# A change to a kernel

A Trainium2 kernel in raw Bass. Each change is traced through the code before it is run; then its result is given, and at the end why.

## The inputs

From the reference program:

~~~python
kernel_name = 'mk_adaln_d1_jaxref_r8_888ff4'
~~~

The reference program's inputs, by name, type and shape:

~~~text
L0_attn_x: float32 [1, 2048, 256]
L0_attn_rms_w: float32 [256]
L0_attn_wq: float32 [256, 256]
L0_attn_wk: float32 [256, 64]
L0_attn_wv: float32 [256, 64]
L0_attn_wo: float32 [256, 256]
L0_ffn_gate_weight: float32 [16, 256]
L0_ffn_e_score_correction_bias: float32 [16]
L0_ffn_gate_w: float32 [16, 128, 256]
L0_ffn_up_w: float32 [16, 128, 256]
L0_ffn_down_w: float32 [16, 256, 128]
L0_ffn_sh_gate_w: float32 [256, 256]
L0_ffn_sh_up_w: float32 [256, 256]
L0_ffn_sh_down_w: float32 [256, 256]
L0_c: float32 [1, 256]
L0_wmod: float32 [256, 1536]
~~~

## The kernel

This version passes the check below. Parts that the changes do not touch are left out, as marked.

~~~python
from contextlib import ExitStack
import concourse.bass as bass
from concourse import mybir
F32 = mybir.dt.float32
F32R = mybir.dt.float32r
BF16 = mybir.dt.bfloat16
ALU = mybir.AluOpType
ACT = mybir.ActivationFunctionType
AX = mybir.AxisListType
P = 128
S = 2048
D = 256
KD = D // P
NH, NKV, HD = 16, 4, 16
WINDOW = 64
NQK = NH + NKV
QKV = (NH + 2 * NKV) * HD
NT = S // P
KEYS = P + WINDOW
BLK = 64
NPAIR = NH // 2
SLOT = 64
NE, TOPK, NGRP, TOPG, EPG = 16, 4, 4, 2, 4
ROUTED_SCALE = 2.5
F = 128
NF = NE + 2
CH = 512
NC = S // CH
TPC = CH // P
GU = KD * 2 * F
WCOLS = NF * GU + NF * D
WCH = WCOLS // NT
DOWN0 = NF * GU
NEG = -3.0e38
SCALE = HD ** -0.5
LN_EPS, RMS_EPS = 1e-5, 1e-6
C_ID, C_COS, C_SIN, C_TRI, C_NHALF = 0, P, P + NT * HD, P + 2 * NT * HD, P + 2 * NT * HD + 16
NCF = C_NHALF + 1
B_ID, B_MQ, B_MQ0, B_MT, B_MT0, B_SEL = 0, P, P + KEYS, P + 2 * KEYS, P + 2 * KEYS + BLK, P + 2 * KEYS + 2 * BLK
NCB = B_SEL + NE
BK_T, BK_PROJ, BK_S, BK_PV, BK_RING = 0, 1, 2, 3, 4
USES = "Q0 Q1 K2 T0 T1 M0 M1 T2 M2 M3 T3 M4 M5 M6 M7".split()
TR_USE = [USES.index(u) for u in ("Q0", "Q1", "K2")]
MAX_USE = [USES.index(f"M{i}") for i in range(NPAIR)]
T_USE = [USES.index(f"T{i}") for i in range(4)]
class Tile:
    def __init__(self, m, d):
        self.m, self.d, self.par = m, d, d % 2
    def __add__(self, k):
        return Tile(self.m, self.d + k)
    def times(self, per, extra=0):
        return self.m * (2 * per) + (per * self.d + extra)
    def half(self, per, extra=0):
        return self.m * per + (per * (self.d // 2) + extra)
    def static(self):
        return isinstance(self.m, int)
    def index(self):
        return self.times(1)
def bc(ap, at, n):
    dims = [list(x) for x in ap.ap]
    dims.insert(at, [0, n])
    return bass.AP(ap.tensor, ap.offset, dims)
def build(nc, x, wqkv, wo, rms_w, gate_weight, bias, wbig, c, wmod, cf, cb, out):
    x1_dram = nc.dram_tensor("x1_scratch", (S, D), F32, kind="Internal").ap()
    with ExitStack() as ctx:
        def sb(name, shape, dt=F32):
            return ctx.enter_context(nc.sbuf_tensor(name, shape, dt))
        def sem(name):
            return ctx.enter_context(nc.semaphore(name))
        banks = [ctx.enter_context(nc.psum_tensor(f"bank{i}", [P, 512], F32)) for i in range(8)]
        w_hi = sb("w_hi", [P, WCOLS], F32R)
        w_lo = sb("w_lo", [P, WCOLS], F32R)
        w_stage = sb("w_stage", [P, WCH])
        wqkv_s = sb("wqkv_s", [P, KD, QKV])
        wo_s = sb("wo_s", [P, KD, D])
        gw_s = sb("gw_s", [P, KD, NE])
# ... lines 77 to 84 left out
        h2_hi = sb("h2_hi", [P, KD, S], F32R)
        h2_lo = sb("h2_lo", [P, KD, S], F32R)
        xs = sb("xs", [P, 4, D])
        x1_o = sb("x1_o", [P, 2, D])
        scratch = sb("scratch", [P, 3072])
        qt = sb("qt", [P, 2, NPAIR, P], F32R)
        kt = sb("kt", [P, 2, NKV, KEYS], F32R)
        qs = sb("qs", [P, NH, SLOT])
        ks = sb("ks", [P, 2 * NKV, SLOT])
        xv = sb("xv", [P, 2 * KD * KEYS + 4 * NKV * (HD + 1)])
        xnt = xv[:, 0:2 * KD * KEYS].rearrange("p (s k t) -> p s k t", s=2, k=KD)
        vv = xv[:, 2 * KD * KEYS:].rearrange("p (s w g d) -> p s w g d", s=2, w=2, g=NKV)
        rt = sb("rt", [P, 7, D])
        logits = sb("logits", [P, NT, NE])
        wt = xv[:, 0:S // 2].bitcast(BF16)
        stat = sb("stat", [P, 2, 6])
        mv = sb("mv", [P, 2, 2])
        tiny = sb("tiny", [P, 9])
        mx = sb("mx", [P, 2, NPAIR])
        ms = sb("ms", [P, 2, 2, NPAIR])
        cb_stage = rt[:, 0:3, :].rearrange("p a b -> p (a b)")[:, 0:NCB]
        rden = sb("rden", [P, NH])
        gtmp = w_stage[:, 0:NT * 28]
        ident = cf_s[:, C_ID:C_ID + P]
        identb = cb_s[:, B_ID:B_ID + P]
        pt = [scratch[:, 512 * i:512 * i + 512] for i in range(2)]
        rope_a = scratch[:, 1024:1344]
        rope_b = scratch[:, 1344:1664]
        rope_o = scratch[:, 1664:1984]
        mt = sb("mt", [4 * NPAIR, P], F32R)
        z, h, xn, attn, attnt, z2, h32 = (rt[:, i, :] for i in range(7))
        xa = [xs[:, 0, :], xs[:, 1, :]]
# ... lines 117 to 125 left out
        s_modp = sem("mod_product")
        s_ones = sem("fixed_parts_written")
        s_xa = [sem("xa_loaded0"), sem("xa_loaded1")]
        s_xb = [sem("xb_loaded0"), sem("xb_loaded1")]
# ... lines 130 to 138 left out
        s_rrms = sem("h_rrms")
        s_xn = sem("xn_ready")
        s_xtr = sem("xn_transposed")
        s_xnt = sem("xnt_ready")
        s_proj = sem("projected")
        s_v = sem("v_ready")
        s_ra = sem("rope_products")
        s_ro = sem("rope_done")
        s_qkhi = sem("qk_high")
        s_qklo = sem("qk_low")
        s_qktr = sem("qk_transposed")
        s_qkt = sem("qkt_ready")
        s_sc = sem("scores_for_max")
# ... lines 152 to 200 left out
        BK_G, BK_U, BK_Y, BK_WB, BK_YT = 0, 2, 4, 6, 6
        sl = [scratch[:, 0:512], scratch[:, 512:1024]]
        aa = [scratch[:, 1024:1536], scratch[:, 1536:2048]]
        wsl = scratch[:, 2048:2560]
        a_hi = [qt[:, 0, 4 * i:4 * i + 4, :].rearrange("p a b -> p (a b)") for i in range(2)]
        a_lo = [qt[:, 1, 4 * i:4 * i + 4, :].rearrange("p a b -> p (a b)") for i in range(2)]
        yt = qs[:].rearrange("p a b -> p (a b)").rearrange("p (k t) -> p k t", k=KD)
        def ytok(pr):
            return x1_o[:, :, :] if pr == 0 else vtok
        vtok = scratch[:, 2560:3072].rearrange("p (t d) -> p t d", t=2)
        sq_junk = scratch[:, 2048:2304]
        ks2 = bass.AP(ks[:].tensor, ks[:].offset, [list(ks[:].ap[0]), [2 * SLOT, NKV], [2 * HD, 4], [1, HD]]).bitcast(F32R)
        k4 = ks[:].rearrange("p (g r) d -> p g r d", r=2)
        SETUP_STEPS = 19
        block = ctx.enter_context(nc.Block())
        LAST = 4
        def turns(eng, body):
            for j in range(LAST):
                body(Tile(0, j), j)
            with eng.Fori(LAST // 2, NT // 2) as m:
                for k in range(2):
                    body(Tile(m, k), None)
            for j in range(NT, NT + LAST):
                body(Tile(0, j), j)
        def live(j, lag):
            return j is None or 0 <= j - lag < NT
        def after(j, lag, back=1):
            return j is None or j - lag - back >= 0
        def ring(u):
            return banks[BK_RING + u % 4]
        @block.sync
        def _(sp):
            sp.dma_start(cf_s[:], cf).then_inc(s_const, 16)
            sp.dma_start(cb_stage, cb).then_inc(s_const, 16)
            sp.dma_start(silu_c[:, 0, :], c).then_inc(s_const, 16)
            sp.dma_start(xa[0], x[0:P, :]).then_inc(s_xa[0], 16)
            for k in range(KD):
                sp.dma_start(wmod_s[:, k, :], wmod[P * k:P * (k + 1), :]).then_inc(s_wmod, 16)
            sp.dma_start(wqkv_s[:], wqkv.rearrange("(k p) n -> p k n", p=P)).then_inc(s_small, 16)
            sp.dma_start(wo_s[:], wo.rearrange("(k p) n -> p k n", p=P)).then_inc(s_small, 16)
            sp.dma_start(gw_s[:], gate_weight.rearrange("(k p) n -> p k n", p=P)).then_inc(s_small, 16)
            sp.dma_start(rms_s[:], rms_w).then_inc(s_small, 16)
            sp.dma_start(bias_s[:], bc(bias.rearrange("(o n) -> o n", o=1)[0, :], 0, P)).then_inc(s_small, 16)
            def body(t, j):
                if live(j, 0) and j != 0:
                    if after(j, 0, 2):
                        sp.wait_ge(s_z, t.times(1, -1))
                    sp.dma_start(xa[t.par], x[bass.ds(t.times(P), P), :]).then_inc(s_xa[t.par], 16)
                n = t + (-4)
                if live(j, 4):
                    sp.wait_ge(s_x1, n.times(1, 1))
                    sp.dma_start(x1_dram[bass.ds(n.times(P), P), :], x1_o[:, n.par, :]).then_inc(s_x1s[n.par], 16)
                if live(j, 0):
                    if after(j, 0):
                        sp.wait_ge(s_wlo, t.times(1))
                    sp.dma_start(w_stage[:], wbig[bass.ds(t.index(), 1), :, :].rearrange("o p n -> (o p) n")).then_inc(s_wl, 16)
                n = t + (-2)
                if live(j, 2):
                    if after(j, 2, 2):
                        sp.wait_ge(s_x1, n.times(1, -1))
                    sp.dma_start(xb[n.par], x[bass.ds(n.times(P), P), :]).then_inc(s_xb[n.par], 16)
                    sp.wait_ge(s_mt, n.times(1, 1))
                    for hf in range(2):
                        for part in range(2):
                            r = (2 * hf + part) * NPAIR
                            row = 64 * hf + 3 * HD + part
                            sp.dma_start(qt[row:row + 1, n.par, :, :].bitcast(F32), mt[r:r + NPAIR, :].bitcast(F32)).then_inc(s_md, 16)
            turns(sp, body)
            for par in range(2):
                sp.wait_ge(s_x1s[par], 16 * NT // 2)
            for pr in range(2):
                sp.sem_inc(s_out[pr], 16)
            with sp.Fori(0, NC) as ci:
                sp.wait_ge(s_fin, ci * 2 + 2)
                sp.dma_start(xs[:], x1_dram[bass.ds(ci * CH, CH), :].rearrange("(t p) d -> p t d", p=P)).then_inc(s_x1l, 16)
                for pr in range(2):
                    sp.wait_ge(s_fin, ci * 2 + (pr + 3))
                    sp.dma_start(out[bass.ds(ci * CH + 2 * P * pr, 2 * P), :].rearrange("(t p) d -> p t d", p=P),
                                 ytok(pr)).then_inc(s_out[pr], 16)
            for pr in range(2):
                sp.wait_ge(s_out[pr], 16 * NC + 16)
        @block.gpsimd
        def _(pool):
            g = nc.gpsimd
            pool.wait_ge(s_const, 48)
            def body(t, j):
# ... lines 287 to 303 left out
                if live(j, 1):
                    pool.wait_ge(s_qkhi, n.times(2, 2))
                    o = rope_o.rearrange("p (n d) -> p n d", d=HD)
                    if after(j, 1):
                        pool.wait_ge(s_qktr, n.times(3))
                    g.tensor_tensor(qs[:, :, 2 * HD:3 * HD].bitcast(F32R), o[:, 0:NH, :], qs[:, :, 0:HD], ALU.subtract).then_inc(s_qklo, 1)
                    g.tensor_tensor(k4[:, :, :, HD:2 * HD].bitcast(F32R), bc(o[:, NH:NQK, :], 2, 2), k4[:, :, :, 0:HD], ALU.subtract).then_inc(s_qklo, 1)
                if live(j, 0):
                    pool.wait_ge(s_msq, t.times(1, 1))
                    g.tensor_tensor(rrms, msq, nhalf, ALU.pow).then_inc(s_rrms, 1)
                    pool.wait_ge(s_whi, t.times(1, 1))
                    pool.wait_ge(s_const, 48)
                    at = t.times(WCH)
                    g.tensor_tensor(w_lo[:, bass.ds(at, WCH)], w_stage[:], w_hi[:, bass.ds(at, WCH)].bitcast(F32), ALU.subtract).then_inc(s_wlo, 1)
            turns(pool, body)
        @block.vector
        def _(dve):
            v = nc.vector
            step = [0]
            def chain(ins, sem_=s_su):
                step[0] += 1
                ins.then_inc(sem_, 1)
                dve.wait_ge(sem_, step[0])
            v.memset(qs[:], 0.0).then_inc(s_ones, 1)
            v.memset(ks[:], 0.0).then_inc(s_ones, 1)
            v.memset(kt[:, 0, :, 0:WINDOW].bitcast(F32), 0.0).then_inc(s_ones, 1)
            v.memset(xnt[:, 0, :, 0:WINDOW], 0.0).then_inc(s_ones, 1)
            v.memset(vv, 1.0).then_inc(s_ones, 1)
            dve.wait_ge(s_ones, 5)
            v.memset(ks[:, :, 3 * HD:3 * HD + 2], -1.0).then_inc(s_ones, 1)
            dve.wait_ge(s_const, 48)
            v.tensor_copy(cb_s[:], cb_stage).then_inc(s_ones, 1)
            dve.wait_ge(s_su_act, 1)
            chain(v.tensor_scalar(silu_c[:, 2, :], silu_c[:, 1, :], 1.0, None, ALU.add))
            chain(v.reciprocal(silu_c[:, 3, :], silu_c[:, 2, :]))
            chain(v.tensor_tensor(silu_c[:, 1, :], silu_c[:, 0, :], silu_c[:, 3, :], ALU.mult))
            chain(v.tensor_copy(c_wide[:], bc(silu_c[:, 1, :], 2, P)))
            dve.wait_ge(s_modp, 1)
            chain(v.tensor_copy(mod_rows[:, 0, :], banks[4][:, 0:D]))
# ... lines 343 to 345 left out
            def gate(g, mag, sgn, to):
                chain(v.tensor_copy(sgn, g))
                chain(v.scalar_tensor_tensor(mag, sgn, -1.0, sgn, ALU.mult, ALU.max))
                chain(v.tensor_scalar(mag, mag, 0.25, None, ALU.max))
                chain(v.tensor_scalar(sgn, g, 0.0, 2.0, ALU.is_ge, ALU.mult))
                return v.scalar_tensor_tensor(to, sgn, -1.0, mag, ALU.add, ALU.mult)
            chain(gate(banks[5][:, 0:D], attn, attnt, z2))
            chain(gate(mod_cols[:, 4:6], tiny[:, 0:2], tiny[:, 2:4], mod_cols[:, 4:6]))
            dve.wait_ge(s_small, 80)
            chain(v.tensor_tensor(wo_s[:], wo_s[:], bc(z2, 1, KD), ALU.mult))
            for k in range(KD):
                ins = v.tensor_scalar(wqkv_s[:, k, :], wqkv_s[:, k, :], rms_s[:, k:k + 1], None, ALU.mult)
                ins.then_inc(s_ones, 1)
            assert step[0] == SETUP_STEPS, step[0]
            def maxima(t, parts):
                for q in parts:
                    a, hf = q // 2, q % 2
                    dve.wait_ge(s_sc, t.times(8, q + 1))
                    v.tensor_reduce(mx[:, hf, 2 * a:2 * a + 2],
                                    ring(MAX_USE[q])[:, 0:2 * KEYS].rearrange("p (h k) -> p h k", h=2),
                                    AX.X, ALU.max).then_inc(s_mxr, 1)
            def body(t, j):
                n = t + (-4)
                if live(j, 4):
                    dve.wait_ge(s_wo, n.times(1, 1))
                    dve.wait_ge(s_xb[n.par], n.half(16, 16))
                    if after(j, 4, 2):
                        dve.wait_ge(s_x1s[n.par], n.half(16))
                    v.tensor_tensor(x1_o[:, n.par, :], banks[BK_PV][:, 0:D], xb[n.par], ALU.add).then_inc(s_x1, 1)
                    dve.wait_ge(s_x1, n.times(1, 1))
                    v.bn_stats(stat[:, 1, :], x1_o[:, n.par, :]).then_inc(s_st2, 1)
                if live(j, 0):
                    dve.wait_ge(s_xa[t.par], t.half(16, 16))
                    v.bn_stats(stat[:, 0, :], xa[t.par]).then_inc(s_st, 1)
                if live(j, 4):
                    dve.wait_ge(s_st2, n.times(1, 1))
# ... lines 382 to 398 left out
                if live(j, 0):
                    dve.wait_ge(s_rstd, t.times(1, 1))
                    if after(j, 0):
                        dve.wait_ge(s_h, t.times(1))
                    v.tensor_scalar(z, xa[t.par], mv[:, 0, 0:1], rstd, ALU.subtract, ALU.mult).then_inc(s_z, 1)
                if live(j, 4):
                    dve.wait_ge(s_rstd2, n.times(1, 1))
                    if after(j, 4):
                        dve.wait_ge(s_z2tr, n.times(1))
                    v.tensor_scalar(z2, x1_o[:, n.par, :], mv[:, 1, 0:1], rstd2, ALU.subtract, ALU.mult).then_inc(s_z2, 1)
                if live(j, 2):
                    maxima(c_, range(2, 4))
# ... lines 411 to 421 left out
                if live(j, 1):
                    dve.wait_ge(s_ra, n.times(2, 2))
                    if after(j, 1):
                        dve.wait_ge(s_qklo, n.times(2))
                    v.tensor_tensor(rope_o, rope_a, rope_b, ALU.add).then_inc(s_ro, 1)
                if live(j, 2):
# ... lines 428 to 440 left out
                if live(j, 2):
# ... lines 442 to 446 left out
                    dve.wait_ge(s_ms, c_.times(2, 1))
                    v.tensor_tensor(ms[:, :, 1, :].bitcast(F32R), mx[:], ms[:, :, 0, :], ALU.subtract).then_inc(s_ms, 1)
                if live(j, 0):
                    dve.wait_ge(s_rrms, t.times(1, 1))
# ... lines 451 to 459 left out
                if live(j, 3):
# ... lines 461 to 466 left out
                    v.tensor_tensor(attn.rearrange("p (h d) -> p h d", h=NH), pv[:, :, 0:HD],
                                    bc(rden[:], 2, HD), ALU.mult).then_inc(s_at, 1)
                if live(j, 4):
                    dve.wait_ge(s_lg, n.times(1, 1))
                    v.tensor_scalar(logits[:, bass.ds(n.index(), 1), :].rearrange("p o e -> p (o e)"),
                                    banks[BK_S][:, 0:NE], 1.0, None, ALU.mult).then_inc(s_lgr, 1)
                    dve.wait_ge(s_h2hi, n.times(1, 1))
                    v.tensor_tensor(h2_lo[:, :, at], h3, h2_hi[:, :, at].bitcast(F32), ALU.subtract).then_inc(s_h2lo, 1)
            turns(dve, body)
            E3 = lambda a: a.rearrange("p (t e) -> p t e", e=NE)
# ... lines 477 to 479 left out
            def link(ins):
                chain(ins, s_r)
# ... lines 482 to 529 left out
            routing_steps.append(step[0])
            v.memset(xv[:, 0:S // 2], 0.0).then_inc(s_wt, 1)
            dve.wait_ge(s_wt, 1)
            for i in range(2):
                dve.wait_ge(s_wtr, i + 1)
                v.tensor_copy(wt[0:48, 1024 * i:1024 * (i + 1)], banks[7][0:48, :].bitcast(BF16)).then_inc(s_wt, 1)
            def act_(ci, i):
                nn = ci * NF + i
                dve.wait_ge(s_u, nn + 1)
                left = sl[i % 2] if i < 2 else wsl
                if i < 2:
                    dve.wait_ge(s_sl, nn + 3)
                else:
                    dve.wait_ge(s_wsl, ci * NE + i)
                v.tensor_tensor(aa[i % 2], left, banks[BK_U + i % 2][:], ALU.mult).then_inc(s_a, 1)
            def low(ci, i):
                nn = ci * NF + i
                dve.wait_ge(s_ahi, nn + 1)
                v.tensor_tensor(a_lo[i % 2], aa[i % 2], a_hi[i % 2].bitcast(F32), ALU.subtract).then_inc(s_alo, 1)
            def weighted(ci, i):
                nn = ci * NF + i
                dve.wait_ge(s_sl, nn + 3)
                dve.wait_ge(s_wb, ci * NE + (i - 1))
                v.tensor_tensor(wsl, sl[i % 2], banks[BK_WB][:], ALU.mult).then_inc(s_wsl, 1)
# ... lines 554 to 570 left out
        def _(act):
# ... lines 572 to 574 left out
            def exps(n, j, i):
                u = T_USE[i]
                act.wait_ge(s_ts, n.times(4, i + 1))
                if i >= 2 or after(j, 3):
                    act.wait_ge(s_pv, n.times(4, i - 1))
                a.activation(pt[i % 2], ring(u)[:], ACT.Exp, scale=SCALE).then_inc(s_ex, 1)
            def evac(n, j, i):
                act.wait_ge(s_qktr, n.times(3, i + 1))
                b = ring(TR_USE[i])[:].rearrange("p (a t) -> p a t", t=P)
                if i == 0 and after(j, 2, 2):
                    act.wait_ge(s_ts, n.times(4, -4))
                if i < 2:
                    a.activation(qt[:, n.par, 4 * i:4 * i + 4, :], b, ACT.Copy).then_inc(s_qkt, 1)
                else:
                    if after(j, 2):
                        act.wait_ge(s_qkt, n.times(4))
                        a.activation(kt[:, n.par, :, 0:WINDOW], kt[:, 1 - n.par, :, P:KEYS].bitcast(F32), ACT.Copy).then_inc(s_qkt, 1)
                    a.activation(kt[:, n.par, :, WINDOW:KEYS], b, ACT.Copy).then_inc(s_qkt, 1 if after(j, 2) else 2)
            def body(t, j):
                n = t + (-2)
                if live(j, 2):
                    for i in range(3):
                        evac(n, j, i)
                n = t + (-1)
                if live(j, 1):
                    act.wait_ge(s_xtr, n.times(1, 1))
                    if after(j, 1, 2):
                        act.wait_ge(s_proj, n.times(1, -1))
                    a.activation(xnt[:, n.par, :, WINDOW:KEYS], banks[BK_T][:, 0:D].rearrange("p (k t) -> p k t", k=KD),
                                 ACT.Copy).then_inc(s_xnt, 1 if after(j, 1) else 2)
                    if after(j, 1):
                        a.activation(xnt[:, n.par, :, 0:WINDOW], xnt[:, 1 - n.par, :, P:KEYS], ACT.Copy).then_inc(s_xnt, 1)
                m = t + (-3)
                if live(j, 3):
                    for i in range(3):
                        exps(m, j, i)
                if live(j, 0):
                    act.wait_ge(s_h, t.times(1, 1))
# ... lines 613 to 617 left out
                if live(j, 1):
                    act.wait_ge(s_ro, n.times(1, 1))
                    if after(j, 1):
                        act.wait_ge(s_qktr, n.times(3))
                    o = rope_o.rearrange("p (n d) -> p n d", d=HD)
                    a.activation(qs[:, :, 0:2 * HD].rearrange("p h (r d) -> p h r d", r=2).bitcast(F32R),
                                 bc(o[:, 0:NH, :], 2, 2), ACT.Copy).then_inc(s_qkhi, 1)
                    a.activation(ks2, bc(o[:, NH:NQK, :], 2, 4), ACT.Copy).then_inc(s_qkhi, 1)
                if live(j, 0):
                    act.wait_ge(s_wl, t.times(16, 16))
                    act.wait_ge(s_const, 48)
                    a.activation(w_hi[:, bass.ds(t.times(WCH), WCH)], w_stage[:], ACT.Copy).then_inc(s_whi, 1)
                n = t + (-2)
                if live(j, 2):
                    act.wait_ge(s_mtr, n.times(1, 1))
                    if after(j, 2):
                        act.wait_ge(s_md, n.times(64))
                    a.activation(mt[:], banks[BK_S][0:4 * NPAIR, 0:P], ACT.Copy).then_inc(s_mt, 1)
                n = t + (-1)
                if live(j, 1):
                    act.wait_ge(s_ra, n.times(2, 2))
                    if j == 1:
                        act.wait_ge(s_ones, 9)
                    if after(j, 1, 2):
                        act.wait_ge(s_pv, n.times(4, -4))
                    a.activation(vv[:, n.par, :, :, 0:HD],
                                 banks[BK_PROJ][:, NQK * HD:NQK * HD + 2 * NKV * HD].rearrange("p (w g d) -> p w g d", w=2, g=NKV),
                                 ACT.Copy).then_inc(s_v, 1)
                if live(j, 3):
                    act.wait_ge(s_atr, m.times(1, 1))
                    if after(j, 3):
                        act.wait_ge(s_wo, m.times(1))
                    a.activation(attnt, banks[BK_T][:, 0:D], ACT.Copy).then_inc(s_att, 1)
            turns(act, body)
            act.wait_ge(s_lgr, NT)
# ... lines 653 to 655 left out
            with act.Fori(0, NC) as ci:
                for i in range(NF + 1):
                    nn = ci * NF + i
                    if i >= 1:
                        act.wait_ge(s_a, nn + 2)
                        act.wait_ge(s_afree, nn)
                        a.activation(a_hi[(i - 1) % 2], aa[(i - 1) % 2], ACT.Copy).then_inc(s_ahi, 1)
                    if i < NF:
                        act.wait_ge(s_g, nn + 1)
                        act.wait_ge(s_a, nn + 1)
                        a.activation(sl[i % 2], banks[BK_G + i % 2][:], ACT.Silu).then_inc(s_sl, 1)
                for k in range(KD):
                    act.wait_ge(s_afree, ci * NF + (NF + 2))
                    a.activation(yt[:, k, :], banks[BK_Y + k][:], ACT.Copy, scale=mod_cols[:, 4 + k:5 + k]).then_inc(s_yt, 1)
        @block.tensor
        def _(pe):
            mm = nc.tensor.matmul
            tr = nc.tensor.transpose
            pe.wait_ge(s_su, 4)
            pe.wait_ge(s_wmod, 16 * KD)
            for bank, lo_, n_ in ((4, 0, 2 * D), (5, 2 * D, D)):
                for k in range(KD):
                    mm(banks[bank][:, 0:n_], c_wide[:, k, :], wmod_s[:, k, lo_:lo_ + n_], start=(k == 0), stop=(k == KD - 1))
            for i in range(6):
                for k in range(KD):
                    last = mm(banks[6][:, i:i + 1], wmod_s[:, k, 3 * D + P * i:3 * D + P * (i + 1)], silu_c[:, 1, k:k + 1],
                              start=(k == 0), stop=(k == KD - 1))
            last.then_inc(s_modp, 1)
            pe.wait_ge(s_ones, 9)
            pe.wait_ge(s_const, 48)
            pe.wait_ge(s_su, SETUP_STEPS)
            def free(t, j, use):
                u = USES.index(use)
                same = u >= 4
                last = USES[u - 4] if same else USES[u + 12 if u < 3 else 11]
                i = int(last[1])
                if last[0] == "M" and live(j if same or j is None else j - 1, 2):
                    c_ = t + (-2 if same else -3)
                    pe.wait_ge(s_mxr, c_.times(8, i + 1))
                elif last[0] == "T" and live(j, 3):
                    pe.wait_ge(s_ex, (t + (-3)).times(4, i + 1))
                elif last[0] in "QK" and live(j, 2):
                    pe.wait_ge(s_qkt, (t + (-2)).times(4, i + 1 if i < 2 else 4))
            def maxpass(t, j, parts):
                n = t + (-2)
                for q in parts:
                    a_, hf, b = q // 2, q % 2, ring(MAX_USE[q])
                    free(t, j, f"M{q}")
                    mq = B_MQ0 if j == 2 else B_MQ
                    mm(b[:, 0:2 * KEYS], identb, bc(cb_s[:, mq:mq + KEYS], 1, 2), start=True, stop=True)
                    if q == 0:
                        pe.wait_ge(s_qkt, n.times(4, 4))
                    for i in range(2):
                        p_ = 2 * a_ + i
                        last = mm(b[:, i * KEYS:(i + 1) * KEYS], qt[64 * hf:64 * hf + 3 * HD, n.par, p_, :],
                                  kt[64 * hf:64 * hf + 3 * HD, n.par, p_ // 2, :], start=False, stop=True, skip_group_check=True)
                    last.then_inc(s_sc, 1)
            def tpass(t, j, i):
                n = t + (-3)
                b2, hf, b = i // 2, i % 2, ring(T_USE[i])
                free(t, j, f"T{i}")
                mq = B_MT0 if j == 3 and b2 == 0 else B_MT
                mm(b[:], identb, bc(cb_s[:, mq:mq + BLK], 1, NPAIR), start=True, stop=True)
                if i == 0:
                    pe.wait_ge(s_md, n.times(64, 64))
                R = 3 * HD + 2
                for g_ in range(NKV):
                    last = mm(b[:, P * g_:P * (g_ + 1)], kt[64 * hf:64 * hf + R, n.par, g_, BLK * b2:BLK * b2 + P],
                              qt[64 * hf:64 * hf + R, n.par, 2 * g_:2 * g_ + 2, BLK * b2:BLK * (b2 + 1)],
                              start=False, stop=True, skip_group_check=True)
                last.then_inc(s_ts, 1)
            def values(n, i):
                b2, hf = i // 2, i % 2
                pe.wait_ge(s_ex, n.times(4, i + 1))
                if i == 0:
                    pe.wait_ge(s_v, n.times(1, 1))
                for p_ in range(NPAIR):
                    h_ = 2 * p_ + hf
                    last = mm(banks[BK_PV][BLK * b2:BLK * (b2 + 1), h_ * (HD + 1):(h_ + 1) * (HD + 1)],
                              pt[i % 2][:, BLK * p_:BLK * (p_ + 1)], vv[:, n.par, 1 - b2, p_ // 2, :], start=True, stop=True)
                last.then_inc(s_pv, 1)
            def qktr(t, j, i):
                u = TR_USE[i]
                free(t, j, USES[u])
                for a_ in range(4):
                    if i < 2:
                        p_ = 4 * i + a_
                        src = qs[:, 2 * p_:2 * p_ + 2, :].rearrange("p a b -> p (a b)")
                    else:
                        src = ks[:, 2 * a_:2 * a_ + 2, :].rearrange("p a b -> p (a b)")
                    last = tr(ring(u)[:, P * a_:P * (a_ + 1)], src, ident)
                last.then_inc(s_qktr, 1)
            def body(t, j):
                b_, c_, d_, f_ = t + (-1), t + (-2), t + (-3), t + (-4)
                if live(j, 2):
                    pe.wait_ge(s_qklo, c_.times(2, 2))
                    for i in range(3):
                        qktr(t, j, i)
                if live(j, 4):
                    pe.wait_ge(s_att, f_.times(1, 1))
                    for k in range(KD):
                        last = mm(banks[BK_PV][:, 0:D], attnt[:, P * k:P * (k + 1)], wo_s[:, k, :], start=(k == 0), stop=(k == KD - 1))
                    last.then_inc(s_wo, 1)
                if live(j, 1):
                    pe.wait_ge(s_xn, b_.times(1, 1))
                    if not live(j, 4) and after(j, 1):
                        pe.wait_ge(s_xnt, b_.times(2))
                    for k in range(KD):
                        last = tr(banks[BK_T][:, P * k:P * (k + 1)], xn[:, P * k:P * (k + 1)], ident)
                    last.then_inc(s_xtr, 1)
                if live(j, 3):
                    if j == NT + 2:
                        pe.wait_ge(s_mxr, 8 * NT)
# ... lines 769 to 777 left out
                if live(j, 2):
                    maxpass(t, j, range(2, 4))
                if live(j, 3):
                    values(d_, 1)
                    tpass(t, j, 3)
                if live(j, 1):
                    pe.wait_ge(s_xnt, b_.times(2, 2))
                    if after(j, 1):
                        pe.wait_ge(s_v, b_.times(1))
                        pe.wait_ge(s_ra, b_.times(2))
                    for k in range(KD):
                        mm(banks[BK_PROJ][:, 0:QKV], xnt[:, b_.par, k, WINDOW:KEYS], wqkv_s[:, k, :], start=(k == 0), stop=(k == KD - 1))
                    for k in range(KD):
                        last = mm(banks[BK_PROJ][:, QKV:QKV + NKV * HD], xnt[:, b_.par, k, 0:P], wqkv_s[:, k, NQK * HD:QKV],
                                  start=(k == 0), stop=(k == KD - 1))
                    last.then_inc(s_proj, 1)
                if live(j, 2):
                    maxpass(t, j, range(4, 6))
                if live(j, 4):
                    pe.wait_ge(s_z2, f_.times(1, 1))
                    for k in range(KD):
                        last = tr(banks[BK_T][:, P * k:P * (k + 1)], z2[:, P * k:P * (k + 1)], ident)
                    last.then_inc(s_z2tr, 1)
                if live(j, 3):
# ... lines 802 to 806 left out
                if live(j, 2):
                    pe.wait_ge(s_ms, c_.times(2, 2))
                    if after(j, 4):
                        pe.wait_ge(s_lgr, f_.times(1))
                    tr(banks[BK_S][0:4 * NPAIR, 0:P], ms[:].rearrange("p a b c -> p (a b c)"), ident).then_inc(s_mtr, 1)
                if live(j, 3):
                    if live(j, 4):
# ... lines 814 to 826 left out
            def wmat(at, n_):
                return w_hi[:, at:at + n_], w_lo[:, at:at + n_]
            def three(bank, whi, wlo, rhi, rlo, start, stop):
                mm(bank, whi, rhi, start=start, stop=False)
                mm(bank, whi, rlo, start=False, stop=False)
                return mm(bank, wlo, rhi, start=False, stop=stop)
# ... lines 833 to 836 left out
            pe.wait_ge(s_x1, NT)
            pe.wait_ge(s_v, NT)
            def spread(ci, i):
                pe.wait_ge(s_wsl, ci * NE + (i - 1))
                if i == 2:
                    pe.wait_ge(s_fin, ci * 2 + 2)
                e = i - 2
                mm(banks[BK_WB][:], bc(cb_s[:, B_SEL + e], 1, P), wt[:, bass.ds(ci * CH, CH)], start=True, stop=True).then_inc(s_wb, 1)
            def gate_up(ci, i):
                nn = ci * NF + i
                for which, bank, sf, sd in ((0, BK_G, s_sl, s_g), (1, BK_U, s_a, s_u)):
                    pe.wait_ge(sf, nn + 1)
                    for k in range(KD):
                        whi, wlo = wmat(i * GU + (2 * k + which) * F, F)
                        last = three(banks[bank + i % 2][:], whi, wlo, h2_hi[:, k, bass.ds(ci * CH, CH)],
                                     h2_lo[:, k, bass.ds(ci * CH, CH)], k == 0, k == KD - 1)
                    last.then_inc(sd, 1)
            def down(ci, i):
                nn = ci * NF + i
                pe.wait_ge(s_alo, nn + 1)
                for k in range(KD):
                    whi, wlo = wmat(DOWN0 + i * D + P * k, P)
                    last = three(banks[BK_Y + k][:], whi, wlo, a_hi[i % 2], a_lo[i % 2], i == 0, i == NF - 1)
                last.then_inc(s_afree, 1)
            def chunk(ci):
                for i in range(NF):
                    if i >= 2:
                        spread(ci, i)
                    gate_up(ci, i)
                    if i == 1:
                        pe.wait_ge(s_yt, ci * 2 + 2)
                    if i >= 1:
                        down(ci, i - 1)
                down(ci, NF - 1)
                finish(ci)
            def finish(ci):
                for pr in range(2):
                    pe.wait_ge(s_yt, ci * 2 + 4)
                    if pr == 0:
                        pe.wait_ge(s_wsl, ci * NE + (NE + 1))
                    for tt in range(2):
                        for k in range(KD):
                            c0 = (2 * pr + tt) * P
                            last = tr(banks[BK_YT + pr][:, D * tt + P * k:D * tt + P * (k + 1)], yt[:, k, c0:c0 + P], ident)
                    last.then_inc(s_ytr, 1)
# ... lines 882 to 893 left out
def _consts():
    import numpy as np
    cf = np.zeros((P, NCF), np.float32)
    cf[:, C_ID:C_ID + P] = np.eye(P)
    inv = (1.0 / 10000.0 ** (np.arange(0, HD, 2) / HD)).astype(np.float32)
    ang = np.arange(S, dtype=np.float32)[:, None] * inv[None, :]
    cos, sin = np.cos(ang.astype(np.float64)), np.sin(ang.astype(np.float64))
    c2 = np.repeat(cos, 2, axis=1).reshape(NT, P, HD).transpose(1, 0, 2)
    s2 = np.stack([-sin, sin], axis=-1).reshape(NT, P, HD).transpose(1, 0, 2)
    cf[:, C_COS:C_COS + NT * HD] = c2.reshape(P, -1)
    cf[:, C_SIN:C_SIN + NT * HD] = s2.reshape(P, -1)
    a = np.arange(NGRP)
    cf[:, C_TRI:C_TRI + 16] = (a[None, :] < a[:, None]).astype(np.float32).reshape(1, 16)
    cf[:, C_NHALF] = -0.5
    cb = np.zeros((P, NCB), np.float32)
    cb[:, B_ID:B_ID + P] = np.eye(P)
    i, j = np.arange(P)[:, None], np.arange(KEYS)[None, :]
    ok = (j >= i) & (j <= i + WINDOW)
    cb[:, B_MQ:B_MQ + KEYS] = np.where(ok, 0, NEG)
    cb[:, B_MQ0:B_MQ0 + KEYS] = np.where(ok & (j >= WINDOW), 0, NEG)
    kk, q = np.arange(P)[:, None], np.arange(BLK)[None, :]
    ok = (kk >= q) & (kk <= q + WINDOW)
    cb[:, B_MT:B_MT + BLK] = np.where(ok, 0, NEG)
    cb[:, B_MT0:B_MT0 + BLK] = np.where(ok & (kk >= BLK), 0, NEG)
    for e in range(NE):
        for part in range(3):
            cb[part * NE + e, B_SEL + e] = 1
    return cf, cb
def kernel(L0_attn_x, L0_attn_rms_w, L0_attn_wq, L0_attn_wk, L0_attn_wv, L0_attn_wo, L0_ffn_gate_weight,
           L0_ffn_e_score_correction_bias, L0_ffn_gate_w, L0_ffn_up_w, L0_ffn_down_w, L0_ffn_sh_gate_w,
           L0_ffn_sh_up_w, L0_ffn_sh_down_w, L0_c, L0_wmod):
    import numpy as np
    import concourse.bacc as bacc
    from concourse.bass_utils import run_bass_kernel_spmd
    A = np.asarray
    gw = np.concatenate([A(L0_ffn_sh_gate_w).reshape(2, F, D), A(L0_ffn_gate_w)])
    uw = np.concatenate([A(L0_ffn_sh_up_w).reshape(2, F, D), A(L0_ffn_up_w)])
    gu = np.stack([gw, uw]).reshape(2, NF, F, KD, P).transpose(4, 1, 3, 0, 2).reshape(P, NF * GU)
    dw = np.concatenate([A(L0_ffn_sh_down_w).reshape(D, 2, F).transpose(1, 0, 2), A(L0_ffn_down_w)])
    dn = dw.transpose(2, 0, 1).reshape(P, NF * D)
    wbig = np.concatenate([gu, dn], axis=1).reshape(P, NT, WCH).transpose(1, 0, 2)
    cf, cb = _consts()
    arrays = {
        "x": A(L0_attn_x).reshape(S, D),
        "wqkv": np.concatenate([A(L0_attn_wq), A(L0_attn_wk), A(L0_attn_wv)], axis=1),
        "wo": A(L0_attn_wo), "rms_w": A(L0_attn_rms_w).reshape(KD, P).T, "gate_weight": A(L0_ffn_gate_weight).T,
        "bias": A(L0_ffn_e_score_correction_bias), "wbig": wbig, "c": A(L0_c).reshape(KD, P).T, "wmod": A(L0_wmod),
        "cf": cf, "cb": cb,
    }
    nc = bacc.Bacc("TRN2", target_bir_lowering=False, num_devices=1)
    ins, args = {}, []
    for name, a in arrays.items():
        a = np.ascontiguousarray(a)
        ins[f"in_{name}"] = a
        args.append(nc.dram_tensor(f"in_{name}", a.shape, mybir.dt.from_np(a.dtype), kind="ExternalInput").ap())
    args.append(nc.dram_tensor("out_0", (S, D), F32, kind="ExternalOutput").ap())
    build(nc, *args)
    r = run_bass_kernel_spmd(nc, [ins], core_ids=[0])
    return r.results[0]["out_0"].reshape(1, S, D)
~~~

## The check

Each version is built for the chip and then run in the instruction-level simulator with its race detector on. The run must end, and the outputs must be finite and agree with the reference within bounds. A version can fail by a data race, a semaphore race, a deadlock, NaN or inf, wrong values, a read of memory that it has not written, or a refusal by the build. The simulator fills memory that was never written with NaN and refuses most reads of bytes that still belong to an earlier tile.

## Change 1, to the kernel above

~~~diff
--- before.py
+++ after.py
@@ -19,6 +19,7 @@
 KEYS = P + WINDOW
 BLK = 64
 NPAIR = NH // 2
+KPAIR = NKV // 2
 SLOT = 64
 NE, TOPK, NGRP, TOPG, EPG = 16, 4, 4, 2, 4
 ROUTED_SCALE = 2.5
@@ -88,12 +89,12 @@
         x1_o = sb("x1_o", [P, 2, D])
         scratch = sb("scratch", [P, 3072])
         qt = sb("qt", [P, 2, NPAIR, P], F32R)
-        kt = sb("kt", [P, 2, NKV, KEYS], F32R)
+        kt = sb("kt", [P, 2, KPAIR, KEYS], F32R)
         qs = sb("qs", [P, NH, SLOT])
-        ks = sb("ks", [P, 2 * NKV, SLOT])
-        xv = sb("xv", [P, 2 * KD * KEYS + 4 * NKV * (HD + 1)])
-        xnt = xv[:, 0:2 * KD * KEYS].rearrange("p (s k t) -> p s k t", s=2, k=KD)
-        vv = xv[:, 2 * KD * KEYS:].rearrange("p (s w g d) -> p s w g d", s=2, w=2, g=NKV)
+        ks = sb("ks", [P, NKV, SLOT])
+        xv = sb("xv", [P, S // 2])
+        xnt = xv[:, 0:2 * KD * P].rearrange("p (s k t) -> p s k t", s=2, k=KD)
+        vv = xv[:, 2 * KD * P:2 * KD * P + 4 * NKV * (HD + 1)].rearrange("p (s w g d) -> p s w g d", s=2, w=2, g=NKV)
         rt = sb("rt", [P, 7, D])
         logits = sb("logits", [P, NT, NE])
         wt = xv[:, 0:S // 2].bitcast(BF16)
@@ -142,6 +143,7 @@
         s_xnt = sem("xnt_ready")
         s_proj = sem("projected")
         s_v = sem("v_ready")
+        s_vw = [sem("v_shifted0"), sem("v_shifted1")]
         s_ra = sem("rope_products")
         s_ro = sem("rope_done")
         s_qkhi = sem("qk_high")
@@ -209,8 +211,7 @@
             return x1_o[:, :, :] if pr == 0 else vtok
         vtok = scratch[:, 2560:3072].rearrange("p (t d) -> p t d", t=2)
         sq_junk = scratch[:, 2048:2304]
-        ks2 = bass.AP(ks[:].tensor, ks[:].offset, [list(ks[:].ap[0]), [2 * SLOT, NKV], [2 * HD, 4], [1, HD]]).bitcast(F32R)
-        k4 = ks[:].rearrange("p (g r) d -> p g r d", r=2)
+        ks2 = bass.AP(ks[:].tensor, ks[:].offset, [list(ks[:].ap[0]), [SLOT, NKV], [2 * HD, 2], [1, HD]]).bitcast(F32R)
         SETUP_STEPS = 19
         block = ctx.enter_context(nc.Block())
         LAST = 4
@@ -226,6 +227,8 @@
             return j is None or 0 <= j - lag < NT
         def after(j, lag, back=1):
             return j is None or j - lag - back >= 0
+        def shifted(t):
+            return t.half(32, 16 if t.par == 0 else 32)
         def ring(u):
             return banks[BK_RING + u % 4]
         @block.sync
@@ -256,6 +259,10 @@
                     sp.dma_start(w_stage[:], wbig[bass.ds(t.index(), 1), :, :].rearrange("o p n -> (o p) n")).then_inc(s_wl, 16)
                 n = t + (-2)
                 if live(j, 2):
+                    sp.wait_ge(s_v, n.times(1, 1))
+                    if after(j, 2):
+                        sp.dma_start(vv[0:WINDOW, n.par, 1, :, :], vv[WINDOW:P, 1 - n.par, 0, :, :]).then_inc(s_vw[n.par], 16)
+                    sp.dma_start(vv[WINDOW:P, n.par, 1, :, :], vv[0:P - WINDOW, n.par, 0, :, :]).then_inc(s_vw[n.par], 16)
                     if after(j, 2, 2):
                         sp.wait_ge(s_x1, n.times(1, -1))
                     sp.dma_start(xb[n.par], x[bass.ds(n.times(P), P), :]).then_inc(s_xb[n.par], 16)
@@ -307,7 +314,7 @@
                     if after(j, 1):
                         pool.wait_ge(s_qktr, n.times(3))
                     g.tensor_tensor(qs[:, :, 2 * HD:3 * HD].bitcast(F32R), o[:, 0:NH, :], qs[:, :, 0:HD], ALU.subtract).then_inc(s_qklo, 1)
-                    g.tensor_tensor(k4[:, :, :, HD:2 * HD].bitcast(F32R), bc(o[:, NH:NQK, :], 2, 2), k4[:, :, :, 0:HD], ALU.subtract).then_inc(s_qklo, 1)
+                    g.tensor_tensor(ks[:, :, HD:2 * HD].bitcast(F32R), o[:, NH:NQK, :], ks[:, :, 0:HD], ALU.subtract).then_inc(s_qklo, 1)
                 if live(j, 0):
                     pool.wait_ge(s_msq, t.times(1, 1))
                     g.tensor_tensor(rrms, msq, nhalf, ALU.pow).then_inc(s_rrms, 1)
@@ -327,9 +334,8 @@
             v.memset(qs[:], 0.0).then_inc(s_ones, 1)
             v.memset(ks[:], 0.0).then_inc(s_ones, 1)
             v.memset(kt[:, 0, :, 0:WINDOW].bitcast(F32), 0.0).then_inc(s_ones, 1)
-            v.memset(xnt[:, 0, :, 0:WINDOW], 0.0).then_inc(s_ones, 1)
             v.memset(vv, 1.0).then_inc(s_ones, 1)
-            dve.wait_ge(s_ones, 5)
+            dve.wait_ge(s_ones, 4)
             v.memset(ks[:, :, 3 * HD:3 * HD + 2], -1.0).then_inc(s_ones, 1)
             dve.wait_ge(s_const, 48)
             v.tensor_copy(cb_s[:], cb_stage).then_inc(s_ones, 1)
@@ -580,7 +586,7 @@
                 a.activation(pt[i % 2], ring(u)[:], ACT.Exp, scale=SCALE).then_inc(s_ex, 1)
             def evac(n, j, i):
                 act.wait_ge(s_qktr, n.times(3, i + 1))
-                b = ring(TR_USE[i])[:].rearrange("p (a t) -> p a t", t=P)
+                b = ring(TR_USE[i])[:, 0:P * (4 if i < 2 else KPAIR)].rearrange("p (a t) -> p a t", t=P)
                 if i == 0 and after(j, 2, 2):
                     act.wait_ge(s_ts, n.times(4, -4))
                 if i < 2:
@@ -600,10 +606,8 @@
                     act.wait_ge(s_xtr, n.times(1, 1))
                     if after(j, 1, 2):
                         act.wait_ge(s_proj, n.times(1, -1))
-                    a.activation(xnt[:, n.par, :, WINDOW:KEYS], banks[BK_T][:, 0:D].rearrange("p (k t) -> p k t", k=KD),
-                                 ACT.Copy).then_inc(s_xnt, 1 if after(j, 1) else 2)
-                    if after(j, 1):
-                        a.activation(xnt[:, n.par, :, 0:WINDOW], xnt[:, 1 - n.par, :, P:KEYS], ACT.Copy).then_inc(s_xnt, 1)
+                    a.activation(xnt[:, n.par, :, :], banks[BK_T][:, 0:D].rearrange("p (k t) -> p k t", k=KD),
+                                 ACT.Copy).then_inc(s_xnt, 1)
                 m = t + (-3)
                 if live(j, 3):
                     for i in range(3):
@@ -622,7 +626,7 @@
                     o = rope_o.rearrange("p (n d) -> p n d", d=HD)
                     a.activation(qs[:, :, 0:2 * HD].rearrange("p h (r d) -> p h r d", r=2).bitcast(F32R),
                                  bc(o[:, 0:NH, :], 2, 2), ACT.Copy).then_inc(s_qkhi, 1)
-                    a.activation(ks2, bc(o[:, NH:NQK, :], 2, 4), ACT.Copy).then_inc(s_qkhi, 1)
+                    a.activation(ks2, bc(o[:, NH:NQK, :], 2, 2), ACT.Copy).then_inc(s_qkhi, 1)
                 if live(j, 0):
                     act.wait_ge(s_wl, t.times(16, 16))
                     act.wait_ge(s_const, 48)
@@ -637,11 +641,12 @@
                 if live(j, 1):
                     act.wait_ge(s_ra, n.times(2, 2))
                     if j == 1:
-                        act.wait_ge(s_ones, 9)
+                        act.wait_ge(s_ones, 8)
                     if after(j, 1, 2):
                         act.wait_ge(s_pv, n.times(4, -4))
-                    a.activation(vv[:, n.par, :, :, 0:HD],
-                                 banks[BK_PROJ][:, NQK * HD:NQK * HD + 2 * NKV * HD].rearrange("p (w g d) -> p w g d", w=2, g=NKV),
+                        act.wait_ge(s_vw[1 - n.par], shifted(n + (-1)))
+                    a.activation(vv[:, n.par, 0, :, 0:HD],
+                                 banks[BK_PROJ][:, NQK * HD:QKV].rearrange("p (g d) -> p g d", g=NKV),
                                  ACT.Copy).then_inc(s_v, 1)
                 if live(j, 3):
                     act.wait_ge(s_atr, m.times(1, 1))
@@ -681,7 +686,7 @@
                     last = mm(banks[6][:, i:i + 1], wmod_s[:, k, 3 * D + P * i:3 * D + P * (i + 1)], silu_c[:, 1, k:k + 1],
                               start=(k == 0), stop=(k == KD - 1))
             last.then_inc(s_modp, 1)
-            pe.wait_ge(s_ones, 9)
+            pe.wait_ge(s_ones, 8)
             pe.wait_ge(s_const, 48)
             pe.wait_ge(s_su, SETUP_STEPS)
             def free(t, j, use):
@@ -708,7 +713,7 @@
                     for i in range(2):
                         p_ = 2 * a_ + i
                         last = mm(b[:, i * KEYS:(i + 1) * KEYS], qt[64 * hf:64 * hf + 3 * HD, n.par, p_, :],
-                                  kt[64 * hf:64 * hf + 3 * HD, n.par, p_ // 2, :], start=False, stop=True, skip_group_check=True)
+                                  kt[64 * hf:64 * hf + 3 * HD, n.par, p_ // 4, :], start=False, stop=True, skip_group_check=True)
                     last.then_inc(s_sc, 1)
             def tpass(t, j, i):
                 n = t + (-3)
@@ -719,9 +724,9 @@
                 if i == 0:
                     pe.wait_ge(s_md, n.times(64, 64))
                 R = 3 * HD + 2
-                for g_ in range(NKV):
-                    last = mm(b[:, P * g_:P * (g_ + 1)], kt[64 * hf:64 * hf + R, n.par, g_, BLK * b2:BLK * b2 + P],
-                              qt[64 * hf:64 * hf + R, n.par, 2 * g_:2 * g_ + 2, BLK * b2:BLK * (b2 + 1)],
+                for a_ in range(KPAIR):
+                    last = mm(b[:, 2 * P * a_:2 * P * (a_ + 1)], kt[64 * hf:64 * hf + R, n.par, a_, BLK * b2:BLK * b2 + P],
+                              qt[64 * hf:64 * hf + R, n.par, 4 * a_:4 * a_ + 4, BLK * b2:BLK * (b2 + 1)],
                               start=False, stop=True, skip_group_check=True)
                 last.then_inc(s_ts, 1)
             def values(n, i):
@@ -729,15 +734,16 @@
                 pe.wait_ge(s_ex, n.times(4, i + 1))
                 if i == 0:
                     pe.wait_ge(s_v, n.times(1, 1))
+                    pe.wait_ge(s_vw[n.par], shifted(n))
                 for p_ in range(NPAIR):
                     h_ = 2 * p_ + hf
                     last = mm(banks[BK_PV][BLK * b2:BLK * (b2 + 1), h_ * (HD + 1):(h_ + 1) * (HD + 1)],
-                              pt[i % 2][:, BLK * p_:BLK * (p_ + 1)], vv[:, n.par, 1 - b2, p_ // 2, :], start=True, stop=True)
+                              pt[i % 2][:, BLK * p_:BLK * (p_ + 1)], vv[:, n.par, 1 - b2, 2 * (p_ // 4) + hf, :], start=True, stop=True)
                 last.then_inc(s_pv, 1)
             def qktr(t, j, i):
                 u = TR_USE[i]
                 free(t, j, USES[u])
-                for a_ in range(4):
+                for a_ in range(4 if i < 2 else KPAIR):
                     if i < 2:
                         p_ = 4 * i + a_
                         src = qs[:, 2 * p_:2 * p_ + 2, :].rearrange("p a b -> p (a b)")
@@ -759,7 +765,7 @@
                 if live(j, 1):
                     pe.wait_ge(s_xn, b_.times(1, 1))
                     if not live(j, 4) and after(j, 1):
-                        pe.wait_ge(s_xnt, b_.times(2))
+                        pe.wait_ge(s_xnt, b_.times(1))
                     for k in range(KD):
                         last = tr(banks[BK_T][:, P * k:P * (k + 1)], xn[:, P * k:P * (k + 1)], ident)
                     last.then_inc(s_xtr, 1)
@@ -781,15 +787,12 @@
                     values(d_, 1)
                     tpass(t, j, 3)
                 if live(j, 1):
-                    pe.wait_ge(s_xnt, b_.times(2, 2))
+                    pe.wait_ge(s_xnt, b_.times(1, 1))
                     if after(j, 1):
                         pe.wait_ge(s_v, b_.times(1))
                         pe.wait_ge(s_ra, b_.times(2))
                     for k in range(KD):
-                        mm(banks[BK_PROJ][:, 0:QKV], xnt[:, b_.par, k, WINDOW:KEYS], wqkv_s[:, k, :], start=(k == 0), stop=(k == KD - 1))
-                    for k in range(KD):
-                        last = mm(banks[BK_PROJ][:, QKV:QKV + NKV * HD], xnt[:, b_.par, k, 0:P], wqkv_s[:, k, NQK * HD:QKV],
-                                  start=(k == 0), stop=(k == KD - 1))
+                        last = mm(banks[BK_PROJ][:, 0:QKV], xnt[:, b_.par, k, :], wqkv_s[:, k, :], start=(k == 0), stop=(k == KD - 1))
                     last.then_inc(s_proj, 1)
                 if live(j, 2):
                     maxpass(t, j, range(4, 6))
@@ -932,11 +935,16 @@
     dw = np.concatenate([A(L0_ffn_sh_down_w).reshape(D, 2, F).transpose(1, 0, 2), A(L0_ffn_down_w)])
     dn = dw.transpose(2, 0, 1).reshape(P, NF * D)
     wbig = np.concatenate([gu, dn], axis=1).reshape(P, NT, WCH).transpose(1, 0, 2)
+    heads = np.arange(NH).reshape(2, NPAIR).T.reshape(-1)
+    kv = np.arange(NKV).reshape(2, KPAIR).T.reshape(-1)
+    wq, wk, wv = (A(w).reshape(D, -1, HD)[:, o].reshape(D, -1)
+                  for w, o in ((L0_attn_wq, heads), (L0_attn_wk, kv), (L0_attn_wv, kv)))
+    wo = A(L0_attn_wo).reshape(NH, HD, D)[heads].reshape(D, D)
     cf, cb = _consts()
     arrays = {
         "x": A(L0_attn_x).reshape(S, D),
-        "wqkv": np.concatenate([A(L0_attn_wq), A(L0_attn_wk), A(L0_attn_wv)], axis=1),
-        "wo": A(L0_attn_wo), "rms_w": A(L0_attn_rms_w).reshape(KD, P).T, "gate_weight": A(L0_ffn_gate_weight).T,
+        "wqkv": np.concatenate([wq, wk, wv], axis=1),
+        "wo": wo, "rms_w": A(L0_attn_rms_w).reshape(KD, P).T, "gate_weight": A(L0_ffn_gate_weight).T,
         "bias": A(L0_ffn_e_score_correction_bias), "wbig": wbig, "c": A(L0_c).reshape(KD, P).T, "wmod": A(L0_wmod),
         "cf": cf, "cb": cb,
     }
~~~

### Trace

1. The hunks, in order.
- `KPAIR` = 2 is new.
- `kt` becomes [P,2,2,192], `ks` [P,4,64] and `xv` [P,1024]. `xnt` is xv columns 0:512 and `vv` columns 512:784.
- Two semaphores `s_vw` are new.
- `ks2` becomes [64,4],[32,2],[1,16], and `k4` goes.
- `shifted(t)` is new.
- SP gains a wait on `s_v` and one or two SBUF copies inside `vv`.
- The Pool k-low subtraction works on `ks` directly.
- One memset goes; the `s_ones` constants 5, 9, 9 become 4, 8, 8.
- `evac` i=2 reads 256 columns.
- `s_xnt` becomes one increment per tile, and the xnt shift copy goes.
- The V evacuation writes only w=0, with an added wait on `s_vw`.
- `maxpass`, `tpass`, `values` and `qktr` take new indices.
- The second projection group goes.
- The host permutes heads in wq, wk, wv and wo.

2. Sizes. xnt is 2·2·128 = 512 and vv is 2·2·4·17 = 272, ending at 784 of 1024. `wt` takes xv 0:1024, which is 2048 bf16, as S needs. SBUF shrinks in `kt`, `ks` and `xv`, so no space sum is needed. Some alias lines (77 to 84, 117 to 125) are left out and are not guessed at.

3. Does the head permutation match the device indices? `heads` puts original head p+8·hf in slot 2p+hf; `kv` is [0,2,1,3], so slot 2a+hf holds original group a+2·hf. Original head p+8·hf uses group (p+8·hf)//4 = p//4+2·hf, which is slot 2(p//4)+hf. `qktr` transposes ks[:,2a:2a+2,:], so rows 64·hf of pair a hold slot 2a+hf. `maxpass` reads `p_ // 4`, `tpass` uses a_ with pairs 4a..4a+3, and `values` reads `2 * (p_ // 4) + hf`. All agree. The wo rows go through `[heads]`, so the contraction agrees as well.

4. K columns. `ks2` writes hi to 0:16 and 32:48 of each 64-wide slot; Pool writes lo to 16:32; -1 sits at 48:50, and 50:64 is zero from `v.memset(ks[:], 0.0)`. Q holds hi, hi, lo, so the products are hi·hi, hi·lo and lo·hi. `bc(o[:, NH:NQK, :], 2, 2)` has shape [P,4,2,16], the same as `ks2`. The Pool operands are both [P,4,16], in SBUF.

5. tpass shapes. The output `2 * P * a_` is 256 columns wide; moving is 4·64 = 256, stationary 128 columns, K = 50. Columns fall at 64·p, which is how `values` reads `pt`. The mask matmul with start=True covers all 512 columns first, so the accumulating matmuls find their bits set and add, as the Trainium skill's PSUM page states. `evac` i=2 reads exactly the 256 columns that two transposes write, into kt[:,par,:,64:192] = [P,2,128]. Its increments are unchanged, so the `s_qkt` count of four a tile stands, and `s_qktr` stays at three a tile.

6. `s_ones` count: qs, ks, kt, vv = 4; the -1 memset makes 5; the cb copy 6; two wqkv scalings 8. The waits for 4 and 8 match. Is the lost xnt memset still needed? xnt has no left margin now; ACT writes all of a slot before PE reads it at `pe.wait_ge(s_xnt, b_.times(1, 1))`. No.

7. `s_xnt`: tile n makes the value n+1. The PE guard before reuse of BK_T, `b_.times(1)`, means tiles to b-1 are copied. ACT's overwrite of slot n.par waits `s_proj` ≥ n-1, so tile n-2's projection is done. The removed copy had the only read across slots. Projection now writes 0:384 once, its last matmul increments `s_proj`, and V is read at 320:384, inside it.

8. `shifted` values. SP issues one copy for tile 0 and two for each later tile (`after(j, 2)` holds from j=3). Even semaphore: tile 0 → 16, tile 2 → 48, tile 4 → 80; the formula gives 0+16, 32+16, 64+16. Odd: tile 1 → 32, tile 3 → 64; the formula gives 32, 64. In the loop with m=2, k=0, PE has d=-3: 64-64+32 = 32, tile 1, right. ACT at m=2, k=0 has n=3 and n+(-1) with d=-2: 64-32+16 = 48, tile 2, on `s_vw[0]`, right. Tail: tile 15 → 224+32 = 256 = 32·8.

9. Can a wait be met by other increments? The skill's DMA page warns that two DMAs sharing a semaphore can satisfy a partial count. Here each wait takes the full sum of everything issued so far. Tile n+2's copies follow `sp.wait_ge(s_v, n.times(1, 1))` for n+2. That increment follows ACT's `s_pv` ≥ 4(n+1), hence PE's wait for tile n; it also follows ACT's own wait for shifted(n). So no later increment arrives early.

10. Memory order on `vv`. The copies read w=0 of tile n and rows 64:128 of tile n-1, both covered by `s_v` ≥ n+1. They write w=1 of slot n.par, last read by values(n-2); `s_v` for n came after ACT waited `s_pv` ≥ 4(n-1). Is tile n-1's w=0 overwritten by tile n+1 while the copy reads it? ACT for n+1 first waits `s_vw[1-n.par]` for shifted(n), where both copies of n have landed. Tile n=1 needs no such wait: its slot held only the memset, which ACT passed at `act.wait_ge(s_ones, 8)`. The two copies of one tile write disjoint partitions and neither reads w=1, so their lack of order is harmless. The PE read waits `pe.wait_ge(s_vw[n.par], shifted(n))`.

11. Contents. w=1 must be previous second half in rows 0:64 and current first half in 64:128, matching both DMAs. The ones column travels with each 17-wide row, from w=0's memset. At tile 0, rows 0:64 of w=1 keep 1.0; they are written, and `B_MT0` masks these keys for b2=0, so their exponentials are zero. The old zero rows are not needed.

12. Deadlock? In turn j SP waits for s_v of tile j-2, produced by ACT in turn j-1. Before that SP needs `s_x1` of tile j-4, whose `s_wo` comes near the start of PE's turn j from ACT's `s_att` of turn j-1, and `s_wlo` of turn j-1. Neither needs ACT's V evacuation of turn j, which is what waits for the copy. The `s_mt` wait of turn j comes after the copies, and ACT makes mt before V. PE needs the copy of tile j-3, issued one turn earlier. No cycle.

13. DVE's later `v.memset(xv[:, 0:S // 2], 0.0)` covers vv. The last copy is awaited by PE's values(15), which leads to `s_wo` and DVE's own x1 addition before routing. Ordered. DMAs between SBUF partitions at 64-row offsets, with contiguous 68-element rows, meet the Trainium skill's dim-0 rule.

14. Forecast. No fault was found. The riskiest new access is the SBUF copy reading the preceding tile's `vv` half while ACT rotates slots; `act.wait_ge(s_vw[1 - n.par], shifted(n + (-1)))` closes it. The residue is left-out lines that might count `s_ones` or `s_xnt`, or alias a shrunk buffer. The version is expected to pass.

Verdict before the run: it passes the check (chance of passing: 88 in 100).

### Result

The version passed the check.

## Why change 1 passed

A near version failed with a semaphore race:

~~~text
SemaphoreRace: PE (I-1976) waits for semaphore $126 v_shifted >= 16, which can be met by SP (I-72) (incremented it to 16) and also by SP (I-85) (incremented it to 48): on hardware the wait may pass after either.
~~~

From that version to this one:

~~~diff
--- before.py
+++ after.py
@@ -144,5 +144,5 @@
         s_proj = sem("projected")
         s_v = sem("v_ready")
-        s_vw = sem("v_shifted")
+        s_vw = [sem("v_shifted0"), sem("v_shifted1")]
         s_ra = sem("rope_products")
         s_ro = sem("rope_done")
@@ -228,4 +228,6 @@
         def after(j, lag, back=1):
             return j is None or j - lag - back >= 0
+        def shifted(t):
+            return t.half(32, 16 if t.par == 0 else 32)
         def ring(u):
             return banks[BK_RING + u % 4]
@@ -260,6 +262,6 @@
                     sp.wait_ge(s_v, n.times(1, 1))
                     if after(j, 2):
-                        sp.dma_start(vv[0:WINDOW, n.par, 1, :, :], vv[WINDOW:P, 1 - n.par, 0, :, :]).then_inc(s_vw, 16)
-                    sp.dma_start(vv[WINDOW:P, n.par, 1, :, :], vv[0:P - WINDOW, n.par, 0, :, :]).then_inc(s_vw, 16)
+                        sp.dma_start(vv[0:WINDOW, n.par, 1, :, :], vv[WINDOW:P, 1 - n.par, 0, :, :]).then_inc(s_vw[n.par], 16)
+                    sp.dma_start(vv[WINDOW:P, n.par, 1, :, :], vv[0:P - WINDOW, n.par, 0, :, :]).then_inc(s_vw[n.par], 16)
                     if after(j, 2, 2):
                         sp.wait_ge(s_x1, n.times(1, -1))
@@ -643,5 +645,5 @@
                     if after(j, 1, 2):
                         act.wait_ge(s_pv, n.times(4, -4))
-                        act.wait_ge(s_vw, n.times(32, -16))
+                        act.wait_ge(s_vw[1 - n.par], shifted(n + (-1)))
                     a.activation(vv[:, n.par, 0, :, 0:HD],
                                  banks[BK_PROJ][:, NQK * HD:QKV].rearrange("p (g d) -> p g d", g=NKV),
@@ -733,5 +735,5 @@
                 if i == 0:
                     pe.wait_ge(s_v, n.times(1, 1))
-                    pe.wait_ge(s_vw, n.times(32, 16))
+                    pe.wait_ge(s_vw[n.par], shifted(n))
                 for p_ in range(NPAIR):
                     h_ = 2 * p_ + hf
~~~

The easiest break was the count that guards the new `vv` copies. The near version put every tile on one `s_vw`. Its PE waited `n.times(32, 16)`, which is 16 for tile 0. Tile 1's two copies raise that same semaphore to 32 and 48, and their own wait, right before them, is only for `s_v` ≥ 2. For tile 1, ACT takes no `s_pv` wait, because `after(j, 1, 2)` is false at j=2. Nothing therefore holds SP's increment to 48 (I-85, likely tile 1's second copy) behind PE's wait for ≥ 16, or behind tile 0's increment to 16, which that wait counts; this is what the message reports.

Here `s_vw[n.par]` separates neighbouring tiles. The next increment of tile n's semaphore belongs to tile n+2. Its copies follow `sp.wait_ge(s_v, n.times(1, 1))`, and that V evacuation follows ACT's `act.wait_ge(s_pv, n.times(4, -4))`, which is 4(n+1) for tile n+2. PE has then finished `values` of tile n, so it is past its wait. `shifted` gives the exact sums: 16, 48, 80 on the even semaphore and 32, 64 on the odd.

The rule comes from the message. The Trainium skill's DMA page gives the chip side: two DMAs in flight on one semaphore can fill a count before the earlier one has landed.

The trace in hindsight. The forecast was right. Step 9 decided it: tile n+2's copies stand behind `s_pv` ≥ 4(n+1), so no later increment can meet tile n's wait. Step 8's sums recount correctly: 16, 48, 80; 32, 64; tail 256; in the loop 32 for tile 1 and 48 for tile 2. Step 3's head mapping, step 6's count of 8 and step 10's slot reuse also hold.

Step 9's added remark about ACT's own wait for shifted(n) does not apply at n = 0: ACT skips that wait for tile 1, and the `s_pv` wait gives the order there.

Step 14 names as riskiest the SBUF copy that reads the preceding tile's `vv` half, and says the ACT wait on `s_vw[1 - n.par]` closes it. The near run shows the reported risk was PE's wait, which step 9 had covered. The doubts left open in steps 2 and 14, about left-out lines that count `s_ones` or `s_xnt` or alias a shrunk buffer, are settled for the checker by the pass.

To carry over. When a change adds DMAs for successive tiles and a consumer waits on their running count, check whether the next tile's DMA can be issued both before that wait has passed and before the DMAs it counts have landed; if it can, give neighbouring tiles separate semaphores and show that reuse of each one is ordered behind the consumer's wait or behind the DMAs which that wait counts.
